# A change to a kernel

A Trainium2 kernel in raw Bass. Each change is traced through the code before it is run; then its result is given, and at the end why.

## The inputs

From the reference program:

~~~python
kernel_name = 'mk_gnn_ffn_d2_gnn_r8_62f190'
~~~

The reference program's inputs, by name, type and shape:

~~~text
x: float32 [6250, 256]
src: int32 [100000]
dst: int32 [100000]
edge_attr_256: float32 [100000, 256]
L0_gnn_W_f: float32 [256, 128]
L0_gnn_a_src_f: float32 [4, 32]
L0_gnn_a_dst_f: float32 [4, 32]
L0_gnn_b_f: float32 [128]
L0_gnn_W_b: float32 [256, 128]
L0_gnn_a_src_b: float32 [4, 32]
L0_gnn_a_dst_b: float32 [4, 32]
L0_gnn_b_b: float32 [128]
L0_gnn_W_fuse: float32 [256, 256]
L0_gnn_b_fuse: float32 [256]
L0_gnn_gamma: float32 [256]
L0_gnn_beta: float32 [256]
L0_gnn_run_mean: float32 [256]
L0_gnn_run_var: float32 [256]
L0_ffn_Wg: float32 [256, 8]
L0_ffn_bg: float32 [8]
L0_ffn_W1: float32 [8, 256, 512]
L0_ffn_b1: float32 [8, 512]
L0_ffn_W2: float32 [8, 512, 256]
L0_ffn_b2: float32 [8, 256]
L1_gnn_Wq: float32 [256, 256]
L1_gnn_bq: float32 [256]
L1_gnn_Wk: float32 [256, 256]
L1_gnn_bk: float32 [256]
L1_gnn_Wv: float32 [256, 256]
L1_gnn_bv: float32 [256]
L1_gnn_We: float32 [256, 256]
L1_gnn_Ws: float32 [256, 256]
L1_gnn_bs: float32 [256]
L1_ffn_W_fx: float32 [256, 512]
L1_ffn_b_fx: float32 [512]
L1_ffn_W_x: float32 [256, 512]
L1_ffn_b_x: float32 [512]
L1_ffn_W_slice: float32 [64, 64]
L1_ffn_b_slice: float32 [64]
L1_ffn_W_q: float32 [64, 64]
L1_ffn_W_k: float32 [64, 64]
L1_ffn_W_v: float32 [64, 64]
L1_ffn_W_out: float32 [512, 256]
L1_ffn_b_out: float32 [256]
L1_ffn_temperature: float32 [1, 8, 1, 1]
~~~

## The kernel

This version passes the check below. Parts that the changes do not touch are left out, as marked.

~~~python
import concourse.bass as bass
from concourse import mybir
from contextlib import ExitStack
FP32 = mybir.dt.float32
BF16 = mybir.dt.bfloat16
I32 = mybir.dt.int32
ALU = mybir.AluOpType
ACT = mybir.ActivationFunctionType
AX = mybir.AxisListType
P = 128
N, D = 6250, 256
E = 100000
# ... lines 13 to 15 left out
B = 8
T = 784
EP = P * T
NBLK = T // B
LO = 64
KEYS = P * LO
# ... lines 22 to 27 left out
EXP = 8
HID = 512
class Chip:
    def semaphores(self, phase, prefix):
        made = []
        def semaphore(name):
            made.append(self.nc.alloc_semaphore(prefix + name))
# ... lines 35 to 44 left out
def row_bcast(v, lo, n):
    return v[lo:lo + n].rearrange("(a n) -> a n", a=1).to_broadcast([P, n])
# ... lines 47 to 57 left out
def constants(c):
    nc = c.nc
    with ExitStack() as s:
        made = s.enter_context(nc.semaphore("const_made"))
# ... lines 62 to 65 left out
        def _(pool):
            nc.gpsimd.memset(c.ident[:], 0.0)
# ... lines 68 to 70 left out
            nc.gpsimd.affine_select(out=c.ident[:], in_=c.ident[:], compare_op=ALU.not_equal, fill=1.0,
                                    base=0, pattern=[[-1, P]], channel_multiplier=1)
            nc.gpsimd.affine_select(out=c.tri[:], in_=c.tri[:], compare_op=ALU.is_gt, fill=0.0,
                                    base=0, pattern=[[-1, P]], channel_multiplier=1)
            nc.gpsimd.affine_select(out=c.triT[:], in_=c.triT[:], compare_op=ALU.is_gt, fill=0.0,
                                    base=0, pattern=[[1, P]], channel_multiplier=-1)
            nc.gpsimd.iota(c.cols[:], [[1, P]], base=0, channel_multiplier=0,
                           allow_small_or_imprecise_dtypes=True)
            pool.drain()
            nc.gpsimd.memset(c.one[:], 1.0)
            nc.gpsimd.memset(c.zrow[:], 0.0).then_inc(made, 1)
        @block.vector
        def _(v):
            nc.vector.memset(c.x[96:128, :], 0.0).then_inc(zero, 1)
            v.wait_ge(made, 1)
            nc.vector.tensor_copy(c.identb[:], c.ident[:])
            nc.vector.tensor_copy(c.colsb[:], c.cols[:])
# ... lines 88 to 98 left out
def layer0_tables(c):
    nc, A = c.nc, c.A
    with ExitStack() as s:
        sb = lambda n, shape, dt=FP32: s.enter_context(nc.sbuf_tensor(n, shape, dt))
        sem = lambda n: s.enter_context(nc.semaphore(n))
        pb = lambda n: s.enter_context(nc.psum_tensor(n, [P, 512], FP32))
# ... lines 105 to 111 left out
        psT = [pb("t_psT0"), pb("t_psT1")]
# ... lines 113 to 118 left out
        def _(sp):
# ... lines 120 to 126 left out
            with sp.Fori(0, NG) as g:
                sp.wait_ge(oc, (g + 1) * GT)
                sp.wait_ge(loaded, 16 * 18)
                for d, tab in enumerate((c.t1, c.t2)):
                    sp.dma_start(tab.rearrange("(p i) w -> p (i w)", i=NI)[:, bass.ds(g * (GT * TW), GT * TW)],
# ... lines 132 to 134 left out
        def _(v):
            nc.vector.memset(av[:], 0.0).then_inc(zeroed, 1)
            with v.Fori(0, NG) as g:
                layernorm_stats(c, v, w, lambda j: c.x[:, bass.ds((g * GT + j) * D, D)], GT, vin, root, g + 1)
                for j in range(GT):
                    nc.vector.tensor_scalar(xln[:, j, :], c.x[:, bass.ds((g * GT + j) * D, D)], w["mv"][:, j, 0:1],
# ... lines 141 to 143 left out
        def _(act):
            for d in range(2):
                act.wait_ge(wt, d + 1)
                nc.scalar.activation(WT[:, d, :, :], psT[d][:, 0:2 * P], ACT.Copy).then_inc(wtc, 1)
# ... lines 148 to 155 left out
            with act.Fori(0, NG) as g:
                act.wait_ge(vin, g + 1)
                nc.scalar.activation(w["rstd"][:], w["rstd"][:], ACT.Sqrt).then_inc(root, 1)
                for j in range(GT):
                    act.wait_ge(tr, g * GT + j + 1)
                    nc.scalar.activation(xT[:, :, j * P:(j + 1) * P],
                                         psT[j % 2][:, 0:2 * P].rearrange("p (k n) -> p k n", k=2),
# ... lines 163 to 169 left out
        def _(pe):
            pe.wait_ge(loaded, 16 * 18)
            for d in range(2):
                for k in range(2):
                    last = nc.tensor.transpose(psT[d][:, k * P:(k + 1) * P], W[:, k, d * TW:d * TW + P], c.ident[:])
# ... lines 175 to 184 left out
            with pe.Fori(0, NG) as g:
                for j in range(GT):
# ... lines 187 to 189 left out
                    for k in range(2):
                        last = nc.tensor.transpose(psT[j % 2][:, k * P:(k + 1) * P], xln[:, j, k * P:(k + 1) * P], c.ident[:])
# ... lines 192 to 197 left out
                        last = nc.tensor.matmul(psO[j % 2][:, 0:2 * TW], xT[:, k, j * P:(j + 1) * P], W[:, k, :],
                                                start=(k == 0), stop=(k == 1))
                    last.then_inc(mm, 1)
                pe.wait_ge(oc, (g + 1) * GT)
def slices_of(p0, p1):
    return [(p0, 112), (112, p1)]
def sort_edges(c):
    nc, A = c.nc, c.A
    U = 2
# ... lines 207 to 223 stand in the diff
            pb = lambda n: s1.enter_context(nc.psum_tensor(n, [P, 512], FP32))
            nxt = sb1("h_nxt", [P, 1], I32)
            down = sb1("h_down", [P, T])
            viol = sb1("h_viol", [P, 2])
            hist, tmp = sb1("h_hist", [P, 2, LO]), sb1("h_tmp", [P, LO])
# ... lines 229 to 234 stand in the diff
            kz, kld, made, used, hd, hc, off, bd, rz, wr, ids, rd, rw, vs, vd = (sem(n) for n in (
                "kz", "kld", "made", "used", "hd", "hc", "off", "bd", "rz", "wr", "ids", "rd", "rw", "vs", "vd"))
            block = s1.enter_context(nc.Block())
            @block.sync
            def _(sp):
                sp.wait_ge(kz, 1)
                for k, name in enumerate(("dst", "src")):
                    a = A[name]
                    for p0, p1 in slices_of(0, P - 1):
                        sp.dma_start(key[p0:p1, k, :], a[p0 * T:p1 * T].rearrange("(p t) -> p t", t=T)).then_inc(kld, 16)
                    sp.dma_start(key[P - 1:P, k, 0:E - full], a[full:E].rearrange("(p t) -> p t", p=1)).then_inc(kld, 16)
                with nc.allow_non_contiguous_dma("one word per partition"):
                    sp.dma_start(nxt[0:P - 1, :], A["dst"][T - 0:T + (P - 2) * T + 1:T].rearrange("(p a) -> p a", a=1)).then_inc(kld, 16)
                ea = A["edge_attr_256"]
                sp.dma_start(c.ea_tail[0:E - 112 * T, :].rearrange("(a n) w -> a (n w)", a=16),
                             ea[112 * T:E, :].rearrange("(a n) w -> a (n w)", a=16)).then_inc(rz, 16)
                sp.dma_start(c.ea_tail[E - 112 * T:16 * T, :].rearrange("(a n) w -> a (n w)", a=16),
# ... lines 252 to 257 left out
                for k in range(2):
                    for q in range(2):
                        sp.dma_start(c.ends[k][q].rearrange("(p l) -> p l", l=LO), ends[:, k, q, :]).then_inc(wr, 16)
                sp.wait_ge(wr, 64)
                sp.wait_ge(rw, 16)
                sp.wait_ge(rz, 64)
            @block.vector
            def _(v):
                nc.vector.memset(key[:], N)
                nc.vector.memset(zeros[:], 0.0)
# ... lines 268 to 275 stand in the diff
                    for u in range(U):
                        v.wait_ge(used, i * U + u + 1)
                        one_hots((i * U + u) * B, u, 0)
                        one_hots((i * U + u) * B, u, 1).then_inc(made, 1)
                nc.vector.tensor_tensor(down[:, 1:T], key[:, 0, 1:T], key[:, 0, 0:T - 1], ALU.is_lt)
                nc.vector.tensor_tensor(down[:, 0:1], nxt[:], key[:, 0, T - 1:T], ALU.is_lt)
                v.drain()
                nc.vector.tensor_reduce(viol[:, 0:1], down[:], AX.X, ALU.add)
                v.wait_ge(ids, 1)
                nc.vector.tensor_copy(rec[:, :, 0:2], key[:].rearrange("p k t -> p t k")).then_inc(rd, 1)
# ... lines 286 to 288 left out
                for k in range(2):
                    nc.vector.tensor_copy(hist[:, k, :], psH[k][:, 0:LO])
# ... lines 291 to 295 left out
                nc.vector.tensor_copy(junk[:, 0:2], tot[:]).then_inc(hc, 1)
                v.wait_ge(off, 1)
                nc.vector.tensor_copy(offs[:], psR[:, 0:2])
                nc.vector.memset(tmp[:], 0.0)
                v.drain()
                for k in range(2):
                    nc.vector.tensor_tensor_scan(base[:, k, :], hist[:, k, :], tmp[:], offs[:, k:k + 1], ALU.add, ALU.add)
                v.drain()
                for k in range(2):
                    nc.vector.tensor_scalar(tmp[:], hist[:, k, :], 0.5, None, ALU.is_ge)
                    nc.vector.tensor_scalar(junk[:, 0:LO], base[:, k, :], -1.0 - EP, None, ALU.add)
                    v.drain()
                    nc.vector.tensor_tensor(base[:, k, :], base[:, k, :], hist[:, k, :], ALU.subtract)
                    nc.vector.tensor_tensor(junk[:, 0:LO], junk[:, 0:LO], tmp[:], ALU.mult)
                    v.drain()
                    nc.vector.tensor_tensor(junk[:, LO:2 * LO], base[:, k, :], nid[:], ALU.subtract)
                    nc.vector.tensor_scalar(ends[:, k, 1, :], junk[:, 0:LO], float(EP), None, ALU.add)
                    v.drain()
                    nc.vector.tensor_tensor(junk[:, LO:2 * LO], junk[:, LO:2 * LO], tmp[:], ALU.mult)
                    v.drain()
                    nc.vector.tensor_tensor(ends[:, k, 0, :], junk[:, LO:2 * LO], nid[:], ALU.add)
                    v.drain()
                nc.vector.tensor_copy(tmp[:], base[:, 0, :]).then_inc(bd, 1)
            @block.tensor
            def _(pe):
                for k in range(2):
                    nc.tensor.matmul(psH[k][:, 0:LO], c.zrow[:, 0:P], c.zrow[:, 0:LO], start=True, stop=False)
                with pe.Fori(0, NBLK // U) as i:
                    for u in range(U):
# ... lines 325 to 331 stand in the diff
                nc.tensor.matmul(psV[:, 0:1], c.one[:, 0:1].to_broadcast([P, P]), viol[:, 1:2], start=True, stop=True)
                for k in range(2):
                    last = nc.tensor.matmul(psH[k][:, 0:LO], c.zrow[:, 0:P], c.zrow[:, 0:LO], start=False, stop=True)
                last.then_inc(hd, 1)
                pe.wait_ge(hc, 1)
                nc.tensor.matmul(psR[:, 0:2], c.triT[:], tot[:], start=True, stop=True).then_inc(off, 1)
            @block.gpsimd
            def _(pool):
                nc.gpsimd.iota(rec[:, :, 2], [[1, T]], base=0, channel_multiplier=T)
                nc.gpsimd.iota(nid[:], [[1, LO]], base=EP, channel_multiplier=LO, allow_small_or_imprecise_dtypes=True)
                nc.gpsimd.memset(rec[:, :, 3], 0)
                pool.drain()
                nc.gpsimd.tensor_scalar(rec[:, :, 2], rec[:, :, 2], E - 1, None, ALU.min).then_inc(ids, 1)
        def rank_pass(k, rec_out, only_if_unsorted):
            with ExitStack() as s2:
                sb2 = lambda n, shape, dt=FP32: s2.enter_context(nc.sbuf_tensor(f"s{k}_{n}", shape, dt))
                sem = c.semaphores(s2, f"s{k}_")
                pb = lambda n, shape=(P, 512), dt=FP32: s2.enter_context(nc.psum_tensor(f"s{k}_{n}", list(shape), dt))
# ... lines 350 to 359 stand in the diff
                psK = [pb(f"psK{q}") for q in range(2)]
                psR = [pb(f"psR{u}") for u in range(U)]
                psH = pb("psH")
                made, tp, tpc, kr, eqd, tbc, lk, lkd, hu, pd, sct0, sct1, rows_free = (sem(n) for n in (
                    "made", "tp", "tpc", "kr", "eqd", "tbc", "lk", "lkd", "hu", "pd", "sct0", "sct1", "rows_free"))
                sct = [sct0, sct1]
                block = s2.enter_context(nc.Block())
                def when(eng):
                    if not only_if_unsorted:
                        return ExitStack()
                    return eng.If(c.flag_on(eng) > 0)
                @block.sync
                def _(sp):
                    with when(sp):
                        sp.sem_inc(rows_free, U)
                        with sp.Fori(0, NBLK // U) as i:
                            for u in range(U):
                                sp.wait_ge(sct[u], (i + 1) * (16 * B))
                                sp.sem_inc(rows_free, 1)
# ... lines 379 to 384 stand in the diff
                        one_hots(0, 0, k).then_inc(made, 1)
# ... lines 386 to 392 stand in the diff
                                nc.vector.tensor_scalar(parts[:, 1 - u, 0, :], keyf[:, 1 - u, :], float(LO), None, ALU.mult)
                                v.drain()
                                nc.vector.scalar_tensor_tensor(out=keyf[:, 1 - u, :], in0=keyf[:, 1 - u, :], scalar=float(LO),
                                                               in1=dig[:, k, 1, bass.ds((blk + 1) * B, B)],
                                                               op0=ALU.mult, op1=ALU.add)
                                one_hots((blk + 1) * B, 1 - u, k).then_inc(made, 1)
                                for j in range(B):
                                    if j % 4 == 0:
                                        v.wait_ge(kr, blk * 2 + j // 4 + 1)
                                    last = nc.vector.scalar_tensor_tensor(
# ... lines 403 to 415 stand in the diff
                                nc.vector.tensor_copy(row[:, u, :, :], rec[:, bass.ds(blk * B, B), :]).then_inc(pd, 1)
                @block.scalar
                def _(act):
                    with when(act):
                        with act.Fori(0, NBLK // U) as i:
                            for u in range(U):
                                blk = i * U + u
# ... lines 423 to 435 stand in the diff
                            for u in range(U):
# ... lines 437 to 443 stand in the diff
                                    for j in range(4 * q, 4 * q + 4):
                                        for n in range(2):
                                            last = nc.tensor.matmul(psK[q][:, (j % 4) * P:(j % 4 + 1) * P],
                                                                    parts[:, u, n, j:j + 1].to_broadcast([P, P]),
# ... lines 448 to 461 stand in the diff
                        with pool.Fori(0, NBLK // U) as i:
                            for u in range(U):
                                pool.wait_ge(pd, i * U + u + 1)
                                c.alone(pool)
                                for j in range(B):
                                    pool.indirect_dma_start(rec_out, bass.IndirectOffsetOnAxis(ap=pos[:, u, j:j + 1], axis=0),
                                                            row[:, u, j, :], None).then_inc(sct[u], 16)
                        for u in range(U):
                            pool.wait_ge(sct[u], 16 * B * (NBLK // U))
        rank_pass(1, c.rec_s, False)
        rank_pass(0, c.rec_d, True)
def targets_logits(c):
    nc = c.nc
    with ExitStack() as s:
        sb = lambda n, shape, dt=FP32: s.enter_context(nc.sbuf_tensor(n, shape, dt))
        sem = c.semaphores(s, "a_")
        startn = sb("a_start", [P, 2, NI], I32)
        logit = sb("a_logit", [P, 2, NI, 4])
        idx = sb("a_idx", [P, 2, GT], I32)
        rows = sb("a_rows", [P, 2, GT, 4])
        val = sb("a_val", [P, 2, T, 4])
# ... lines 483 to 486 left out
        def _(sp):
            for d, (tab, rec) in enumerate(((c.t1, c.rec_d), (c.t2, c.rec_s))):
                sp.dma_start(c.rec[:, d, :, :], rec.rearrange("(p t) w -> p t w", p=P)).then_inc(rl, 16)
                sp.dma_start(startn[:, d, :], c.ends[d][0][0:NI * P].rearrange("(p i) -> p i", i=NI)).then_inc(ld, 16)
                sp.dma_start(logit[:, d, :, :], tab.rearrange("(p i) w -> p i w", i=NI)[:, :, 132:136]).then_inc(ld, 16)
# ... lines 492 to 496 left out
        def _(pool):
            pool.wait_ge(ld, 64)
            pool.wait_ge(rl, 32)
            with pool.Fori(0, NG) as g:
                nc.gpsimd.tensor_copy(idx[:], startn[:, :, bass.ds(g * GT, GT)])
                nc.gpsimd.tensor_copy(rows[:], logit[:, :, bass.ds(g * GT, GT), :])
                pool.drain()
                for j in range(GT):
                    for d, st in enumerate((c.st_f, c.st_b)):
                        pool.indirect_dma_start(st, bass.IndirectOffsetOnAxis(ap=idx[:, d, j:j + 1], axis=0),
# ... lines 507 to 509 left out
            for d, (tab, col) in enumerate(((c.t1, 0), (c.t2, 1))):
                pool.indirect_dma_start(first[:, d, :], None, tab,
                                        bass.IndirectOffsetOnAxis(ap=c.rec[:, d, 0, col:col + 1], axis=0)).then_inc(fg, 16)
            pool.wait_ge(fg, 32)
        @block.vector
        def _(v):
            v.wait_ge(rl, 32)
            for d in range(2):
                k = c.rec[:, d, :, d]
                nc.vector.memset(c.sep[:, d, 0:1], 0.0)
                nc.vector.tensor_tensor(c.sep[:, d, 1:T], k[:, 1:T], k[:, 0:T - 1], ALU.is_equal)
# ... lines 521 to 531 left out
def order_attributes(c):
    nc, A = c.nc, c.A
    U = 2
    with ExitStack() as s:
        sb = lambda n, shape, dt=FP32: s.enter_context(nc.sbuf_tensor("o_" + n, shape, dt))
        sem = c.semaphores(s, "o_")
        idx, rows = sb("idx", [P, U, B, 4], I32), sb("rows", [P, U, B, D])
# ... lines 539 to 542 left out
        def _(pool):
            with pool.If(c.flag_on(pool) > 0):
                with pool.Fori(0, NBLK // U) as i:
                    for u in range(U):
                        pool.wait_ge(free, i * U + u + 1)
                        c.alone(pool)
                        nc.gpsimd.tensor_copy(idx[:, u], c.rec[:, 0, bass.ds((i * U + u) * B, B), :]).then_inc(staged, 1)
                        pool.wait_ge(staged, i * U + u + 1)
                        c.alone(pool)
                        for j in range(B):
                            pool.indirect_dma_start(rows[:, u, j, :], None, A["edge_attr_256"],
                                                    bass.IndirectOffsetOnAxis(ap=idx[:, u, j, 2:3], axis=0)).then_inc(got[u], 16)
        @block.sync
        def _(sp):
            with sp.If(c.flag_on(sp) > 0):
                sp.sem_inc(free, U)
                with sp.Fori(0, NBLK // U) as i:
                    for u in range(U):
                        sp.wait_ge(got[u], (i + 1) * (16 * B))
                        sp.dma_start(c.ea_sorted.rearrange("(p t) w -> p (t w)", p=P)[:, bass.ds((i * U + u) * (B * D), B * D)],
# ... lines 563 to 565 left out
def edge_pass(c, layer):
    nc, A = c.nc, c.A
    U = 2
    B1 = B + 1
    state = c.state[layer]
    with ExitStack() as s:
        sb = lambda n, shape, dt=FP32: s.enter_context(nc.sbuf_tensor(f"e{layer}_{n}", shape, dt))
        sem = c.semaphores(s, f"e{layer}_")
        pb = lambda n: s.enter_context(nc.psum_tensor(f"e{layer}_{n}", [P, 512], FP32))
        idx = sb("idx", [P, U, 2, B, 4], I32)
        if layer == 0:
            g1, g2 = sb("g1", [P, U, B, TW]), sb("g2", [P, U, B, TW])
        else:
# ... lines 579 to 581 left out
            psT = [pb(f"psT{n}") for n in range(4)]
# ... lines 583 to 601 left out
        def _(sp):
# ... lines 603 to 609 left out
            def load_attributes(b, u):
                at_ = bass.ds(b * (B * D), B * D)
                rows = lambda a: a.rearrange("(p t) w -> p (t w)", t=T)[:, at_]
                with sp.If(unsorted > 0):
                    sp.dma_start(ea[0:112, u, :, :], rows(c.ea_sorted[0:112 * T, :])).then_inc(eg[u], 16)
                    sp.dma_start(ea[112:P, u, :, :], rows(c.ea_sorted[112 * T:EP, :])).then_inc(eg[u], 16)
                with sp.Else():
                    sp.dma_start(ea[0:112, u, :, :], rows(A["edge_attr_256"][0:112 * T, :])).then_inc(eg[u], 16)
                    sp.dma_start(ea[112:P, u, :, :], rows(c.ea_tail)).then_inc(eg[u], 16)
            def store(i, u):
                blk = i * U + u
                sp.wait_ge(act_st, blk + 2)
                sp.dma_start(state[0:EP, :].rearrange("(p t) w -> p (t w)", p=P)[:, bass.ds(blk * (B * SW), B * SW)],
# ... lines 623 to 639 left out
        def _(pool):
            pool.sem_inc(used, U)
            pool.sem_inc(q_used, U)
            with pool.Fori(0, NBLK // U) as i:
                for u in range(U):
# ... lines 645 to 649 left out
                    for d in range(nd):
                        last = nc.gpsimd.tensor_copy(idx[:, u, d, :, :], c.rec[:, d, bass.ds(blk * B, B), :])
# ... lines 652 to 654 left out
                    at_ = lambda d, j, w: bass.IndirectOffsetOnAxis(ap=idx[:, u, d, j, w:w + 1], axis=0)
# ... lines 656 to 667 left out
        def _(v):
# ... lines 669 to 679 left out
            with v.Fori(0, NBLK // U) as i:
                for u in range(U):
                    blk = i * U + u
                    for d in range(2):
                        k = d if layer == 0 else 0
                        copy(sepb[:, 4 * d:4 * d + 4, 1:B1],
                             c.sep[:, k, bass.ds(blk * B, B)].unsqueeze(1).to_broadcast([P, 4, B]))
                    if layer == 0:
                        v.wait_ge(gat[u], (i + 1) * ngat)
                        for d, g in enumerate((g1, g2)):
                            tt(at[:, 4 * d:4 * d + 4, 1:B1].rearrange("p h b -> p b h"), g[:, u, :, P:P + 4],
                               c.ar[:, bass.ds(blk * B, B), 4 * d:4 * d + 4], ALU.add)
# ... lines 692 to 720 left out
                    wt = lambda h0, n: cw[:, 1, h0:h0 + n, 1:B1].rearrange("p h b -> p b h").unsqueeze(3).to_broadcast([P, B, n, C])
# ... lines 722 to 741 left out
        def _(act):
            act.sem_inc(act_st, 1)
            def transposed_attributes(blk):
                if layer == 1:
                    for m in range(4):
                        act.wait_ge(tp, blk * 4 + m + 1)
                        nc.scalar.activation(eaT[:, m, :, :, :].rearrange("p a b c -> p (a b c)"), psT[m][:, :],
                                             ACT.Copy).then_inc(tcp, 1)
            def one_block(blk, u, ahead):
# ... lines 751 to 756 left out
                nc.scalar.activation(fx[:].rearrange("p (h k) b -> p h k b", k=C),
                                     cw[:, 0, :, :].unsqueeze(2).to_broadcast([P, H, C, B1]), ACT.Copy).then_inc(fxd, 1)
# ... lines 759 to 773 left out
        if layer == 1:
            @block.tensor
            def _(pe):
                pe.wait_ge(ld, 16)
                with pe.Fori(0, NBLK // U) as i:
                    for u in range(U):
                        blk = i * U + u
                        pe.wait_ge(eg[u], (i + 1) * 32)
                        def turn(m):
                            for j in range(2):
                                for k in range(2):
                                    o = (2 * j + k) * P
                                    last = nc.tensor.transpose(psT[m][:, o:o + P], ea[:, u, 2 * m + j, k * P:(k + 1) * P],
                                                               c.ident[:])
# ... lines 788 to 800 left out
def join_tails(c, layer):
# ... lines 802 to 805 left out
    with ExitStack() as s:
        sb = lambda n, shape, dt=FP32: s.enter_context(nc.sbuf_tensor(f"j{layer}_{n}", shape, dt))
        sem = c.semaphores(s, f"j{layer}_")
        pb = lambda n: s.enter_context(nc.psum_tensor(f"j{layer}_{n}", [P, 512], FP32))
        nxt = sb("nxt", [P, nd], I32)
        last, opened, key, first, before = (sb(n, [P, nd]) for n in ("last", "open", "key", "first", "before"))
        same, pen = sb("same", [P, nd, P]), sb("pen", [P, nd, P])
        junk = sb("junk", [P, nd, P])
# ... lines 814 to 816 left out
        psK = [pb("psK0"), pb("psK1")]
# ... lines 818 to 822 left out
        def _(sp):
            sp.wait_ge(nz, 1)
            for d, rec in enumerate((c.rec_d, c.rec_s)[0:nd]):
                with nc.allow_non_contiguous_dma("one word of each partition's first record"):
                    sp.dma_start(nxt[0:P - 1, d:d + 1],
                                 rec.rearrange("(p t) w -> p t w", t=T)[1:P, 0, d:d + 1]).then_inc(nl, 16)
            sp.wait_ge(nl, 16 * nd)
        @block.vector
        def _(v):
            tt, ts, copy = nc.vector.tensor_tensor, nc.vector.tensor_scalar, nc.vector.tensor_copy
            nc.vector.memset(nxt[:], -1).then_inc(nz, 1)
            for d in range(nd):
                copy(last[:, d:d + 1], c.rec[:, d, T - 1, d:d + 1])
            v.wait_ge(nl, 16 * nd)
            v.drain()
            tt(opened[:], last[:], nxt[:], ALU.is_equal)
            ts(last[:], last[:], 1.0, None, ALU.add)
            v.drain()
            tt(key[:], last[:], opened[:], ALU.mult)
            v.drain()
            ts(key[:], key[:], 1.0, None, ALU.subtract)
            v.drain()
            copy(junk[:, 0, 0:nd], key[:]).then_inc(kd, 1)
            v.wait_ge(kr, 1)
            for d in range(nd):
                ts(same[:, d, :], psK[d][:, 0:P], key[:, d:d + 1], None, ALU.is_equal)
            v.drain()
            for d in range(nd):
                nc.vector.scalar_tensor_tensor(out=junk[:, d, :], in0=same[:, d, :], scalar=1.0, in1=c.tri[:],
                                               op0=ALU.mult, op1=ALU.mult, accum_out=before[:, d:d + 1])
# ... lines 853 to 867 left out
            for d in range(nd):
                tt(scaled[:, d, 0:wd].rearrange("p (h k) -> p h k", k=C),
                   c.tail[:, d * wd:(d + 1) * wd].rearrange("p (h k) -> p h k", k=C),
                   fac[:, d * hd:(d + 1) * hd].unsqueeze(2).to_broadcast([P, hd, C]), ALU.mult)
# ... lines 872 to 886 left out
        def _(pe):
            for h in range(H):
                op = nc.tensor.matmul(psM[h // 4][:, (h % 4) * P:(h % 4 + 1) * P],
                                      c.tail[:, MX + h:MX + h + 1].to_broadcast([P, P]), c.ident[:], start=True, stop=True)
            op.then_inc(mr, 1)
            pe.wait_ge(kd, 1)
            for d in range(nd):
                op = nc.tensor.matmul(psK[d][:, 0:P], key[:, d:d + 1].to_broadcast([P, P]), c.ident[:], start=True, stop=True)
# ... lines 895 to 899 left out
def combine(c, layer):
# ... lines 901 to 906 left out
    with ExitStack() as s:
        sb = lambda n, shape, dt=FP32: s.enter_context(nc.sbuf_tensor(f"c{layer}_{n}", shape, dt))
        sem = c.semaphores(s, f"c{layer}_")
        pb = lambda n: s.enter_context(nc.psum_tensor(f"c{layer}_{n}", [P, 512], FP32))
        endn = sb("endn", [P, nd, NI], I32)
        idx = sb("idx", [P, nd, GT], I32)
        r = sb("r", [P, nd, GT, SW])
        nrow = sb("nrow", [P, P])
        oh = sb("oh", [P, nd, GT, P])
# ... lines 916 to 928 left out
        if layer == 0:
# ... lines 930 to 932 left out
            psT, psF = [pb("psT0"), pb("psT1")], [pb("psF0"), pb("psF1")]
# ... lines 934 to 936 left out
        def _(sp):
            for d in range(nd):
                sp.dma_start(endn[:, d, :], c.ends[d][1][0:NI * P].rearrange("(p i) -> p i", i=NI)).then_inc(ld, 16)
            if layer == 0:
# ... lines 941 to 945 left out
                with sp.Fori(0, NG) as g:
                    sp.wait_ge(used, g + 1)
                    for d, tab in enumerate((c.t1, c.t2)):
                        sp.dma_start(own[:, d, :, :],
                                     tab.rearrange("(p i) w -> p (i w)", i=NI)[:, bass.ds(g * (GT * TW), GT * TW)]).then_inc(tl, 16)
        @block.gpsimd
        def _(pool):
            pool.wait_ge(ld, nld)
            with pool.Fori(0, NG) as g:
                pool.wait_ge(used, g + 1)
                c.alone(pool)
                nc.gpsimd.tensor_copy(idx[:], endn[:, :, bass.ds(g * GT, GT)])
                pool.drain()
                for d in range(nd):
                    for j in range(GT):
                        pool.indirect_dma_start(r[:, d, j, :], None, c.state[layer],
                                                bass.IndirectOffsetOnAxis(ap=idx[:, d, j:j + 1], axis=0)).then_inc(gat, 16)
        @block.vector
        def _(v):
# ... lines 965 to 981 left out
            with v.Fori(0, NG) as g:
                for d in range(nd):
                    for j in range(GT):
                        last = ts(oh[:, d, j, :], nrow[:], float(j), c.fkey[:, d:d + 1], ALU.add, ALU.is_equal)
# ... lines 986 to 996 left out
                for d in range(nd):
                    tt(mc[:, d], cc[:, d, :, wd + hd:wd + 2 * hd], pres[:, d, :].unsqueeze(2).to_broadcast([P, GT, hd]), ALU.add)
# ... lines 999 to 1035 left out
                for n in range(parts):
                    for d in range(nd):
                        src = (r[:, d, :, d * wd:(d + 1) * wd], cc[:, d, :, 0:wd], own[:, d, :, 0:wd] if layer == 0 else None)[n]
                        dst = num if n == 0 else tmp
                        tt(hk(dst[:, :, d * wd:(d + 1) * wd]), hk(src),
                           xa[:, d, n].unsqueeze(3).to_broadcast([P, GT, hd, C]), ALU.mult)
# ... lines 1042 to 1045 left out
                xg = c.x[:, bass.ds(g * (GT * D), GT * D)]
                flat = lambda a: a.rearrange("p i d -> p (i d)")
                if layer == 0:
                    tt(num[:], num[:], vec[:, 0, :].unsqueeze(1).to_broadcast([P, GT, D]), ALU.add).then_inc(catd, 1)
# ... lines 1050 to 1054 left out
                    tt(tmp[:], tmp[:], vec[:, 5, :].unsqueeze(1).to_broadcast([P, GT, D]), ALU.add)
# ... lines 1056 to 1061 left out
        def _(act):
# ... lines 1063 to 1066 left out
            with act.Fori(0, NG) as g:
# ... lines 1068 to 1073 left out
                if layer == 0:
                    for j in range(GT):
                        act.wait_ge(tr, g * GT + j + 1)
                        nc.scalar.activation(cT[:, :, j * P:(j + 1) * P],
                                             psT[j % 2][:, 0:2 * P].rearrange("p (k n) -> p k n", k=2), ACT.Copy).then_inc(tc, 1)
        @block.tensor
        def _(pe):
            pe.wait_ge(ld, nld)
            with pe.Fori(0, NG) as g:
                pe.wait_ge(ohd, g + 1)
                for n in range(nd * GT):
                    if n >= 2:
                        pe.wait_ge(ccd, g * (nd * GT) + n - 1)
                    nc.tensor.matmul(psC[n % 2][:, 0:wc], oh[:, n // GT, n % GT, :],
# ... lines 1088 to 1125 left out
def experts(c):
    nc, A = c.nc, c.A
    HC = HID // P
# ... lines 1129 to 1132 left out
    with ExitStack() as s:
        sb = lambda n, shape, dt=FP32: s.enter_context(nc.sbuf_tensor("m_" + n, shape, dt))
        sem = c.semaphores(s, "m_")
        pb = lambda n: s.enter_context(nc.psum_tensor("m_" + n, [P, 512], FP32))
# ... lines 1137 to 1142 left out
        gate, rank, mask = sb("gate", [P, GT, EXP]), sb("rank", [P, GT, EXP]), sb("mask", [P, 2, GT, EXP])
# ... lines 1144 to 1147 left out
        psH = [pb(f"psH{n}") for n in range(HC)]
# ... lines 1149 to 1183 left out
        def _(v):
# ... lines 1185 to 1188 left out
            def step(g, par, n):
# ... lines 1190 to 1204 left out
                elif n == GATE:
# ... lines 1206 to 1220 left out
                    ts(mask[:, par], rank[:], 1.5, None, ALU.is_lt).then_inc(md, 1)
# ... lines 1222 to 1227 left out
            def unit(g, par, u):
                for u in (u - 1,) if 0 < u < UNITS - 1 else (u - 1, u) if u else ():
                    t0, n = halves[u % 2]
# ... lines 1231 to 1239 left out
        def _(act):
            act.wait_ge(ld, 16 * (3 + 3 * EXP))
            def step(g, par, n):
# ... lines 1243 to 1250 left out
                elif n == MASK:
                    for q, (t0, m) in enumerate(halves):
                        act.wait_ge(mt_, g * 2 + q + 1)
                        nc.scalar.activation(maskT[:, t0 * P:(t0 + m) * P], psM[q][0:EXP, 0:m * P], ACT.Copy).then_inc(mc, 1)
# ... lines 1255 to 1262 left out
        def _(pe):
# ... lines 1264 to 1296 left out
            def hidden(g, par, u):
                t0, n = halves[u % 2]
# ... lines 1299 to 1304 left out
            def output(g, u):
                t0, n = halves[u % 2]
# ... lines 1307 to 1321 left out
def layer1_tables(c):
    nc, A = c.nc, c.A
    with ExitStack() as s:
        sb = lambda n, shape, dt=FP32: s.enter_context(nc.sbuf_tensor("q_" + n, shape, dt))
        sem = c.semaphores(s, "q_")
        pb = lambda n: s.enter_context(nc.psum_tensor("q_" + n, [P, 512], FP32))
# ... lines 1328 to 1331 left out
        psT = [pb("psT0"), pb("psT1")]
# ... lines 1333 to 1337 left out
        def _(sp):
# ... lines 1339 to 1341 left out
            with sp.Fori(0, NG) as g:
                sp.wait_ge(rows, g + 1)
                sp.dma_start(c.q.rearrange("(p i) w -> p (i w)", i=NI)[:, bass.ds(g * (GT * D), GT * D)], qrow[:]).then_inc(st, 16)
# ... lines 1345 to 1405 left out
def slice_attention(c):
# ... lines 1407 to 1409 left out
    with ExitStack() as s:
        sb = lambda n, shape, dt=FP32: s.enter_context(nc.sbuf_tensor("f_" + n, shape, dt))
# ... lines 1412 to 1419 left out
        with ExitStack() as s1:
# ... lines 1421 to 1426 left out
            def _(sp):
# ... lines 1428 to 1437 left out
                sp.dma_start(bfx[:], A[f + "b_fx"].rearrange("(a n) -> a n", a=1).to_broadcast([SG, 512])).then_inc(ld, 16)
                sp.dma_start(bout[:], row_bcast(A[f + "b_out"], 0, D)).then_inc(ld, 16)
                sp.dma_start(temp[:], A[f + "temperature"].rearrange("a h b c -> a (h b c)").to_broadcast([P, SH])).then_inc(ld, 16)
# ... lines 1441 to 1484 left out
        with ExitStack() as s2:
            sb2 = lambda n, shape, dt=FP32: s2.enter_context(nc.sbuf_tensor("f2_" + n, shape, dt))
# ... lines 1487 to 1489 left out
            pb2 = lambda n: s2.enter_context(nc.psum_tensor("f2_" + n, [P, 512], FP32))
            psT = [pb2("psT0"), pb2("psT1")]
            psL = [pb2("psL0"), pb2("psL1")]
            psS = [pb2(f"psS{q}") for q in range(SQ)]
            ri, one, vin, root, xr, tr, tc, lg, lgd, ex, exd, wd, wr, wrc, acc, st, sd = (sem("2" + n) for n in (
# ... lines 1495 to 1498 left out
            def _(sp):
                with sp.Fori(0, NG) as g:
                    sp.wait_ge(wrc, (g + 1) * GT)
                    sp.dma_start(c.wT[:, bass.ds(g * (SQ * GT * P), SQ * GT * P)], wtT[:]).then_inc(st, 16)
# ... lines 1503 to 1508 left out
            def _(v):
                tt, ts = nc.vector.tensor_tensor, nc.vector.tensor_scalar
                nc.vector.memset(xln[:, :, ones:XW], 1.0).then_inc(one, 1)
# ... lines 1512 to 1540 left out
            def _(act):
                with act.Fori(0, NG) as g:
# ... lines 1543 to 1545 left out
                    for j in range(GT):
                        act.wait_ge(wr, g * GT + j + 1)
                        nc.scalar.activation(wtT[:, :, j * P:(j + 1) * P],
                                             psT[j % 2][:, :].rearrange("p (q n) -> p q n", q=SQ), ACT.Copy).then_inc(wrc, 1)
                    act.wait_ge(st, (g + 1) * 16)
            @block.tensor
            def _(pe):
# ... lines 1553 to 1555 left out
                pe.wait_ge(one, 1)
# ... lines 1557 to 1750 left out
        sb = lambda n, shape, dt=FP32: s.enter_context(nc.sbuf_tensor(n, shape, dt))
        c.x = sb("x", [P, NI * D])
        c.ident, c.tri, c.triT, c.cols = (sb(n, [P, P]) for n in ("ident", "tri", "triT", "cols"))
        c.identb, c.colsb = sb("identb", [P, P], BF16), sb("colsb", [P, P], BF16)
        c.zrow, c.one = sb("zrow", [P, 2 * D]), sb("one", [P, 1])
# ... lines 1756 to 1807 left out
~~~

## The check

Each version is built for the chip and then run in the instruction-level simulator with its race detector on. The run must end, and the outputs must be finite and agree with the reference within bounds. A version can fail by a data race, a semaphore race, a deadlock, NaN or inf, wrong values, a read of memory that it has not written, or a refusal by the build. The simulator fills memory that was never written with NaN and refuses most reads of bytes that still belong to an earlier tile.

## Change 1, to the kernel above

~~~diff
--- before.py
+++ after.py
@@ -207,17 +207,17 @@
     with ExitStack() as s:
         sb = lambda n, shape, dt=FP32: s.enter_context(nc.sbuf_tensor(n, shape, dt))
         key = sb("s_key", [P, 2, T], I32)
-        dig = sb("s_dig", [P, 2, 2, T + B], I32)
+        dig = sb("s_dig", [P, 2, 2, T + B], BF16)
         rec = sb("s_rec", [P, T, 4], I32)
-        oh = sb("s_oh", [P, U, 2, B, P], BF16)
-        ol = sb("s_ol", [P, U, 2, B, LO], BF16)
+        oh = sb("s_oh", [P, U, 2, P, B], BF16)
+        ol = sb("s_ol", [P, U, 2, LO, B], BF16)
+        places = sb("s_places", [P, P, B], BF16)
         base = sb("s_base", [P, 2, LO])
         full = (P - 1) * T
         def one_hots(t0, u, k):
-            nc.vector.tensor_tensor(oh[:, u, k, :, :], c.colsb[:, :].unsqueeze(1).to_broadcast([P, B, P]),
-                                    dig[:, k, 0, bass.ds(t0, B)].unsqueeze(2).to_broadcast([P, B, P]), ALU.is_equal)
-            return nc.vector.tensor_tensor(ol[:, u, k, :, :], c.colsb[:, 0:LO].unsqueeze(1).to_broadcast([P, B, LO]),
-                                           dig[:, k, 1, bass.ds(t0, B)].unsqueeze(2).to_broadcast([P, B, LO]), ALU.is_equal)
+            digit = lambda q, n: dig[:, k, q, bass.ds(t0, B)].unsqueeze(1).to_broadcast([P, n, B])
+            nc.vector.tensor_tensor(oh[:, u, k, :, :], places[:], digit(0, P), ALU.is_equal)
+            return nc.vector.tensor_tensor(ol[:, u, k, :, :], places[:, 0:LO, :], digit(1, LO), ALU.is_equal)
         with ExitStack() as s1:
             sb1 = lambda n, shape, dt=FP32: s1.enter_context(nc.sbuf_tensor(n, shape, dt))
             sem = c.semaphores(s1, "h_")
@@ -229,6 +229,7 @@
             junk, tot, offs = sb1("h_junk", [P, P]), sb1("h_tot", [P, 2]), sb1("h_offs", [P, 2])
             nid = sb1("h_nid", [P, LO])
             zeros = sb1("h_zeros", [P, T * 4])
+            digits = sb1("h_digits", [P, 2, 2, T], I32)
             ends = sb1("h_ends", [P, 2, 2, LO], I32)
             psH = [pb("h_psH0"), pb("h_psH1")]
             psR, psV = pb("h_psR"), pb("h_psV")
@@ -268,8 +269,12 @@
                 nc.vector.memset(nxt[:], N).then_inc(kz, 1)
                 nc.vector.memset(dig[:, :, :, T:T + B], 0)
                 v.wait_ge(kld, 112)
-                nc.vector.tensor_scalar(dig[:, :, 0, 0:T], key[:], 6, None, ALU.logical_shift_right)
-                nc.vector.tensor_scalar(dig[:, :, 1, 0:T], key[:], LO - 1, None, ALU.bitwise_and)
+                nc.vector.tensor_copy(places[:], c.colsb[:].unsqueeze(2).to_broadcast([P, P, B]))
+                nc.vector.tensor_scalar(digits[:, 0], key[:], 6, None, ALU.logical_shift_right)
+                nc.vector.tensor_scalar(digits[:, 1], key[:], LO - 1, None, ALU.bitwise_and)
+                v.drain()
+                for q in range(2):
+                    nc.vector.tensor_copy(dig[:, :, q, 0:T], digits[:, q])
                 v.drain()
                 v.sem_inc(used, U)
                 with v.Fori(0, NBLK // U) as i:
@@ -325,7 +330,7 @@
                         pe.wait_ge(made, i * U + u + 1)
                         for k in range(2):
                             for j in range(B):
-                                last = nc.tensor.matmul(psH[k][:, 0:LO], oh[:, u, k, j, :], ol[:, u, k, j, :],
+                                last = nc.tensor.matmul(psH[k][:, 0:LO], oh[:, u, k, :, j], ol[:, u, k, :, j],
                                                         start=False, stop=False)
                         last.then_inc(used, 1)
                 pe.wait_ge(vs, 1)
@@ -350,10 +355,10 @@
                 keyf = sb2("kf", [P, U, B])
                 parts = sb2("kp", [P, U, 2, B], BF16)
                 oht = sb2("oht", [P, U, B, P])
-                tab = sb2("tab", [P, B, LO])
-                junk = sb2("junk", [P, B, P], BF16)
+                tab = sb2("tab", [P, B // 2, LO])
+                junk = sb2("junk", [P, B + B // 2, P], BF16)
                 hit = sb2("hit", [P, B, LO])
-                rank = sb2("rank", [P, 2, B])
+                rank = sb2("rank", [P, 3, B])
                 pos = sb2("pos", [P, U, B], I32)
                 row = sb2("row", [P, U, B, 4], I32)
                 psT = [pb(f"psT{u}", (P, 1024), BF16) for u in range(U)]
@@ -379,6 +384,7 @@
                 @block.vector
                 def _(v):
                     with when(v):
+                        nc.vector.memset(rank[:], 0.0)
                         nc.vector.tensor_copy(keyf[:, 0, :], key[:, k, 0:B])
                         nc.vector.tensor_scalar(parts[:, 0, 0, :], dig[:, k, 0, 0:B], float(LO), None, ALU.mult)
                         nc.vector.tensor_copy(parts[:, 0, 1, :], dig[:, k, 1, 0:B])
@@ -386,7 +392,7 @@
                         with v.Fori(0, NBLK // U) as i:
                             for u in range(U):
                                 blk = i * U + u
-                                v.wait_ge(hu, (blk + U) * B)
+                                v.wait_ge(hu, (blk + U) * (B // 2))
                                 nc.vector.tensor_copy(keyf[:, 1 - u, :], dig[:, k, 0, bass.ds((blk + 1) * B, B)])
                                 nc.vector.tensor_copy(parts[:, 1 - u, 1, :], dig[:, k, 1, bass.ds((blk + 1) * B, B)])
                                 v.drain()
@@ -403,13 +409,19 @@
                                         out=junk[:, j, :], in0=psK[j // 4][:, (j % 4) * P:(j % 4 + 1) * P],
                                         scalar=keyf[:, u, j:j + 1], in1=c.tri[:], op0=ALU.is_equal, op1=ALU.mult,
                                         accum_out=rank[:, 0, j:j + 1])
+                                    if j % 2:
+                                        last = nc.vector.scalar_tensor_tensor(
+                                            out=junk[:, B + j // 2, :], in0=psK[j // 4][:, (j % 4 - 1) * P:(j % 4) * P],
+                                            scalar=keyf[:, u, j:j + 1], in1=c.one[:].to_broadcast([P, P]), op0=ALU.is_equal,
+                                            op1=ALU.mult, accum_out=rank[:, 2, j:j + 1])
                                     if j % 4 == 3:
                                         last.then_inc(eqd, 1)
                                 v.wait_ge(lk, blk + 1)
                                 nc.vector.tensor_tensor(hit[:], psR[u][:, :].rearrange("p (j l) -> p j l", l=LO),
-                                                        ol[:, u, k, :, :], ALU.mult).then_inc(lkd, 1)
+                                                        ol[:, u, k, :, :].rearrange("p l j -> p j l"), ALU.mult).then_inc(lkd, 1)
                                 v.drain()
                                 nc.vector.tensor_reduce(rank[:, 1, :], hit[:], AX.X, ALU.add)
+                                nc.vector.tensor_tensor(rank[:, 0, :], rank[:, 0, :], rank[:, 2, :], ALU.add)
                                 v.drain()
                                 v.wait_ge(rows_free, blk + 1)
                                 nc.vector.tensor_tensor(pos[:, u, :], rank[:, 0, :], rank[:, 1, :], ALU.add)
@@ -423,13 +435,13 @@
                                 act.wait_ge(tp, blk + 1)
                                 nc.scalar.activation(oht[:, u, :, :].rearrange("p j n -> p (j n)"), psT[u][:, :],
                                                      ACT.Copy).then_inc(tpc, 1)
-                                for j in range(B):
-                                    act.wait_ge(hu, (blk + U) * B + j)
+                                for j in range(B // 2):
+                                    act.wait_ge(hu, (blk + U) * (B // 2) + j)
                                     nc.scalar.activation(tab[:, j, :], psH[:, 0:LO], ACT.Copy).then_inc(tbc, 1)
                 @block.tensor
                 def _(pe):
                     with when(pe):
-                        nc.tensor.matmul(psH[:, 0:LO], c.ident[:], base[:, k, :], start=True, stop=True).then_inc(hu, U * B)
+                        nc.tensor.matmul(psH[:, 0:LO], c.ident[:], base[:, k, :], start=True, stop=True).then_inc(hu, U * (B // 2))
                         pe.sem_inc(eqd, 2)
                         pe.sem_inc(lkd, U)
                         with pe.Fori(0, NBLK // U) as i:
@@ -437,7 +449,7 @@
                                 blk = i * U + u
                                 pe.wait_ge(made, blk + 1)
                                 for j in range(B):
-                                    last = nc.tensor.transpose(psT[u][:, j * P:(j + 1) * P], oh[:, u, k, j, :], c.identb[:])
+                                    last = nc.tensor.transpose(psT[u][:, j * P:(j + 1) * P], oh[:, u, k, :, j], c.identb[:])
                                 last.then_inc(tp, 1)
                                 for q in range(2):
                                     pe.wait_ge(eqd, blk * 2 + q + 1)
@@ -448,14 +460,16 @@
                                                                     c.identb[:], start=(n == 0), stop=(n == 1))
                                     last.then_inc(kr, 1)
                                 pe.wait_ge(lkd, blk + 1)
-                                for j in range(B):
-                                    pe.wait_ge(tbc, blk * B + j + 1)
-                                    last = nc.tensor.matmul(psR[u][:, j * LO:(j + 1) * LO], oht[:, u, j, :], tab[:, j, :],
-                                                            start=True, stop=True)
-                                    if j == B - 1:
-                                        last.then_inc(lk, 1)
-                                    nc.tensor.matmul(psH[:, 0:LO], oh[:, u, k, j, :], ol[:, u, k, j, :],
-                                                     start=False, stop=True, skip_group_check=True).then_inc(hu, 1)
+                                for m in range(B // 2):
+                                    pe.wait_ge(tbc, blk * (B // 2) + m + 1)
+                                    for j in (2 * m, 2 * m + 1):
+                                        last = nc.tensor.matmul(psH[:, 0:LO], oh[:, u, k, :, j], ol[:, u, k, :, j],
+                                                                start=False, stop=True, skip_group_check=True)
+                                    last.then_inc(hu, 1)
+                                    for j in (2 * m, 2 * m + 1):
+                                        last = nc.tensor.matmul(psR[u][:, j * LO:(j + 1) * LO], oht[:, u, j, :], tab[:, m, :],
+                                                                start=True, stop=True)
+                                last.then_inc(lk, 1)
                 @block.gpsimd
                 def _(pool):
                     with when(pool):
~~~

### Trace

1. The hunks in order.
   - `dig` goes from I32 to BF16. `oh` and `ol` swap their last two axes. `places` [P, P, B] BF16 is new, and `one_hots` compares `places` with a broadcast digit.
   - `digits` [P, 2, 2, T] I32 is new in the first scope.
   - The digit split goes into `digits` and is then copied to `dig`. `places` is filled from `c.colsb`.
   - The histogram matmuls take `oh[:, u, k, :, j]` and `ol[:, u, k, :, j]`.
   - `tab` shrinks to B // 2 slots, `junk` grows to 12, and `rank` grows to 3 rows.
   - `rank` gets a memset. The vector wait on `hu` uses B // 2.
   - An extra count runs at odd j into `rank[:, 2, j]`, `ol` is permuted for `hit`, and a rank sum is added.
   - The scalar engine makes 4 table copies per block, and the first `hu` increment is U * 4 = 8.
   - The transposes take strided `oh`.
   - The tensor loop goes over pairs m, updating `psH` before the `psR` lookups.

2. Shapes. `places[:]` is [128, 128, 8]. `digit(0, P)` takes [P, 8], unsqueezes and broadcasts to [P, 128, 8], and `oh[:, u, k, :, :]` is [128, 128, 8]. For `ol`, `places[:, 0:LO, :]` is [128, 64, 8]. The slice `oh[:, u, k, :, j]` is [P, 128] with step 8, and `ol[:, u, k, :, j]` is [P, 64] with step 8. Each has partitions in dim 0 and one element step, so both are legal operands. `hit` gets `ol` as [P, 8, 64], matching `psR` viewed as "p (j l)". All of these agree.

3. Is BF16 exact? Keys reach the pad value 6250, so the high digit is at most 97, the low digit at most 63, and the columns at most 127. Each fits 8 significant bits. `parts` holds digit * 64, which is also exact. `keyf` is FP32, so 97 * 64 + 63 is exact. The bitwise ops stay int32 to int32 in `digits`, and only the plain copy converts. No value changes.

4. Who writes the new buffers first? `places` is copied from `c.colsb`, which `constants` fills. Both `digits` halves are written, then `v.drain()`, then `dig[:, :, q, 0:T]` is copied from `digits[:, q]`: [P, 2, T] on both sides, with q and k in the right places. Another `v.drain()` comes before the loop. The tail `dig[..., T:T + B]` is memset, and the last rank block (97) reads t0 = 98 * 8 = 784 = T, which ends at T + B. The Trainium skill says the Vector pipeline flush alone does not make a same-engine read-after-write safe. Here each dependent pair has an explicit drain between.

5. `rank`. The memset precedes `keyf` and `parts`, and the drain inside block 0 comes before the first accumulator write. Even columns of row 2 therefore stay 0, and odd ones are rewritten each block. The sum `rank[:, 0] + rank[:, 2]` follows the `v.drain()` after `hit`. It shares no bytes with the `tensor_reduce` beside it, which writes row 1. Another drain precedes `pos`. `junk[:, B + j // 2]` uses slots 8 to 11 of 12.

6. Does the extra count read PSUM too early or too late? At j = 1 it reads `psK[0]` columns 0:128, at j = 3 256:384, and at j = 5 `psK[1]` 0:128. The bank is always the one already covered by the `kr` wait at j % 4 == 0. At j = 3 and 7 `last` is the extra instruction, so `eqd` rises after both readers. One tensor input is in PSUM and the other is `c.one` broadcast from SBUF, set before `made` in `constants`. This access is guarded.

7. Is the pair arithmetic right? Formerly column j saw a table holding all earlier columns. Now columns 2m and 2m + 1 both see the table before the pair. Column 2m + 1 misses column 2m, and the extra instruction counts every partition of column j - 1 whose key equals `keyf[:, u, j]`: is_equal, multiplied by 1, summed. The rank is the same number as before.

8. `hu` and `tbc` by hand.
   - Start: `hu` = 8. In block 0 the scalar engine waits 8 + 0, copies `tab[:, 0]`, and `tbc` becomes 1. The tensor engine waits 1, runs two `psH` matmuls, and `hu` = 9. The scalar engine waits 9 for `tab[:, 1]`. The end of block 0 gives `hu` = 12 and `tbc` = 4.
   - Block 1 waits 3 * 4 = 12, so it matches. Block 50: waits from 208, ends 212. Block 97: waits from 396, ends at 400, with `tbc` = 392.
   - No count is short, and each `psH` write waits for the copy that read the previous state.

9. `hu` now rises before the `psR` matmuls that read `tab[:, m]`. Can the scalar engine overwrite a slot in use? Slot 0 for block 1 waits 12, the increment of m = 3 in block 0. The slot 0 lookups were issued after m = 0's update, so they precede it. Slot 3 for block 1 waits 15, from m = 2 of block 1, issued after block 0's last lookups. The Trainium skill states that matmuls start and complete in program order, so every old reader has finished.

10. Does the vector wait still protect the one-hots? In block blk it overwrites half 1 - u after `hu` >= 8 + 4 * blk, meaning all `psH` matmuls of blk - 1 are complete. Only lookups of blk - 1 may remain, and they read `oht` and `tab`, not `oh` or `ol`. The transposes and `parts` readers come earlier. The `hit` reader of `ol` is on the vector queue itself, with drains after it.

11. `lk` is on the last lookup, m = 3, j = 7, which follows every other `psR` write. `lkd` starts at 2, so block blk waits for the reader of blk - 2 in the same `psR[u]`. `oht[:, u]` is rewritten only after `tp` for blk + 2, whose transposes follow the lookups. `psH`, `psK`, `psR` are full 2 KiB tensors, so no bank is shared between them.

12. Could the engines block one another? `eqd` starts at 2 and `lkd` at 2. No cycle appears.

13. Space. In the first scope: `dig` -6336, `places` +2048, `digits` +12544, so net +8256 bytes per partition. In the rank scope `junk` +1024, `tab` -1024, `rank` +32, plus the outer -4288. Printed arrays of the first scope come to about 70 KiB. Resident allocations lie partly in omitted lines, so the total cannot be formed; nothing printed shows 208 KiB exceeded.

14. The riskiest new access is the lookup of `tab[:, m]` after `hu` has been raised. It is closed by `act.wait_ge(hu, (blk + U) * (B // 2) + j)` with in-order matmul completion. The unsummed space of the first scope is the remaining doubt. The forecast is that the version passes.

Verdict before the run: it passes the check (chance of passing: 88 in 100).

### Result

The version passed the check.

## Why change 1 passed

A near version failed with a data race:

~~~text
RaceCondition: Single-core race (core 0)
WRITE(s1_junk) without proper synchronization with prior op WRITE(s1_junk) which is DVE instruction #611, but this WRITE is only synchronized with DVE instructions through #607.
[cut]
~~~

From that version to this one:

~~~diff
--- before.py
+++ after.py
@@ -357,5 +357,5 @@
                 oht = sb2("oht", [P, U, B, P])
                 tab = sb2("tab", [P, B // 2, LO])
-                junk = sb2("junk", [P, B, P], BF16)
+                junk = sb2("junk", [P, B + B // 2, P], BF16)
                 hit = sb2("hit", [P, B, LO])
                 rank = sb2("rank", [P, 3, B])
@@ -412,5 +412,5 @@
                                     if j % 2:
                                         last = nc.vector.scalar_tensor_tensor(
-                                            out=junk[:, j - 1, :], in0=psK[j // 4][:, (j % 4 - 1) * P:(j % 4) * P],
+                                            out=junk[:, B + j // 2, :], in0=psK[j // 4][:, (j % 4 - 1) * P:(j % 4) * P],
                                             scalar=keyf[:, u, j:j + 1], in1=c.one[:].to_broadcast([P, P]), op0=ALU.is_equal,
                                             op1=ALU.mult, accum_out=rank[:, 2, j:j + 1])
~~~

The place most easily broken is the discarded elementwise output of the added count. Only its `accum_out=rank[:, 2, j:j + 1]` is wanted, but the instruction must also write `out` somewhere. Here that is `junk[:, B + j // 2, :]`, slots 8 to 11, which no other instruction of the block writes; the existing count writes `junk[:, j, :]`, slots 0 to 7. `junk` is declared `[P, B + B // 2, P]`, so slot 11 exists.

The near version had `out=junk[:, j - 1, :]` and only B slots. At j = 1 that is slot 0, which the count at j = 0 has just written; slots 2, 4 and 6 repeat it. Only the j = 1 count stands between the two writers, with no drain or semaphore wait on Vector's own work. The message says so: WRITE(s1_junk) against a prior Vector WRITE(s1_junk), instruction #611, synchronized only through #607. It does not name the slot; an even slot written twice is likely, since that is all the two lines change.

The rule is the message's: two Vector writes of the same bytes need an order even on one engine. Between blocks, the same slots are rewritten only after the `v.drain()` calls that follow `hit` and the rank sum.

On a chip. No chip run of this version is shown, and a pass in the simulator leaves that open.

The trace in hindsight. The forecast was right. Step 5 came nearest to deciding it: "slots 8 to 11 of 12" is correct (8 + 1 // 2 = 8, 8 + 7 // 2 = 11). It tested only bounds, though, and did not say that those slots are disjoint from 0 to 7, which is what the near version lost. Step 14 named the `tab` lookup as riskiest; that order does hold, but the near failure lay in `junk`. The recounts of `hu` (8, 12, 208, 212, 396, 400) and `tbc` (392) agree, as does the net 8256 bytes. Step 13 rested on left-out allocations; the pass settles that space suffices for the build.

To carry over. When an instruction is added only for its accumulator output, check that its discarded `out` misses every slot written by neighbours on the same engine since the last drain or wait on that engine's own work.
